# A change to a kernel

A Trainium2 kernel in Tile. Each change is traced through the code before it is run; then its result is given, and at the end why.

## The inputs

The reference program's inputs, by name, type and shape:

~~~text
x: float32 [4, 512, 512]
ctx_512: float32 [4, 512, 128]
L0_xattn_q_norm_w: float32 [512]
L0_xattn_k_norm_w: float32 [128]
L0_xattn_w_out: float32 [512, 512]
L0_ffn_W_router: float32 [512, 8]
L0_ffn_W_gate: float32 [512, 1376]
L0_ffn_W_up: float32 [512, 1376]
L0_ffn_W_down: float32 [1376, 512]
L0_ffn_sA_gate: float32 [512, 8]
L0_ffn_sB_gate: float32 [8, 1376]
L0_ffn_sA_up: float32 [512, 8]
L0_ffn_sB_up: float32 [8, 1376]
L0_ffn_sA_down: float32 [1376, 8]
L0_ffn_sB_down: float32 [8, 512]
L0_ffn_A_gate: float32 [8, 512, 8]
L0_ffn_B_gate: float32 [8, 8, 1376]
L0_ffn_A_up: float32 [8, 512, 8]
L0_ffn_B_up: float32 [8, 8, 1376]
L0_ffn_A_down: float32 [8, 1376, 8]
L0_ffn_B_down: float32 [8, 8, 512]
L0_ffn_expert_bias: float32 [8]
L1_xattn_W_k: float32 [128, 128]
L1_xattn_b_k: float32 [128]
L1_xattn_ln_gamma: float32 [512]
L1_xattn_ln_beta: float32 [512]
L1_ffn_router_w: float32 [64, 512]
L1_ffn_w_gate: float32 [64, 512, 192]
L1_ffn_w_up: float32 [64, 512, 192]
L1_ffn_w_down: float32 [64, 192, 512]
~~~

## The kernel

This version passes the check below. Parts that the changes do not touch are left out, as marked.

~~~python
import math
from contextlib import ExitStack
import concourse.bass as bass
import concourse.tile as tile
from concourse import mybir
from concourse.masks import make_causal_mask, make_identity
from concourse._compat import with_exitstack
F32 = mybir.dt.float32
F32R = mybir.dt.float32r
BF16 = mybir.dt.bfloat16
F16 = mybir.dt.float16
I32 = mybir.dt.int32
AF = mybir.ActivationFunctionType
ALU = mybir.AluOpType
AX = mybir.AxisListType
P = 128
B, T, C = 4, 512, 512
CK = 128
NT = B * T // P
TB = T // P
NC = C // P
NG, NN, HD = 4, 4, 32
NE0, RANK, DFF = 8, 8, 1376
RE = RANK * NE0 + RANK
FCH = [(f, min(P, DFF - f)) for f in range(0, DFF, P)]
NE, TOPK, F, CAP = 64, 8, 192, 128
ROWS = B * T + CAP
TINY = 2.0**-126
XE = C + NE
GROUPS = [(0, 1, 2), (3, 4, 5), (6, 7, 8), (9, 10)]
WA = 104
AHEAD = 10
RZ = P - RE
@with_exitstack
def kernel_body(ctx: ExitStack, tc: tile.TileContext, a: dict, out: bass.AP):
    nc = tc.nc
    pool = lambda name, bufs, **kw: tc.tile_pool(name=name, bufs=bufs, **kw)
    PSUM = bass.MemoryType.PSUM
    cst = ctx.enter_context(pool("cst", 1))
    sm = ctx.enter_context(pool("sm", 4))
    dram = ctx.enter_context(pool("dram", 1, space=bass.MemoryType.DRAM))
    ident = cst.tile([P, P], F32, name="ident")
    make_identity(nc, ident)
    nhalf = cst.tile([P, 8], F32, name="nhalf")
    nc.gpsimd.memset(nhalf, -0.5)
    def rpow(dst, src, eps):
        n = src.shape[1]
        e = sm.tile([P, 8], F32, tag="rpow", name="rpow")
        nc.vector.tensor_scalar(e[:, :n], src, eps, None, ALU.add)
        nc.gpsimd.tensor_tensor(dst, e[:, :n], nhalf[:, :n], ALU.pow)
    def moments(src, n=1):
        mv = sm.tile([P, n, 2], F32, tag=f"mv{n}", name="mv")
        for i, s in enumerate(src):
            st = sm.tile([P, 6], F32, tag="st", name="st")
            nc.vector.bn_stats(st, s)
            nc.vector.bn_aggr(mv[:, i, :], st)
        return mv
    def split(hi, lo, src):
        nc.scalar.copy(hi, src)
        nc.vector.tensor_tensor(lo, src, hi.bitcast(F32), ALU.subtract)
    def products(to, left, right, start, stop):
        pairs = ((0, 0), (0, 1), (1, 0))
        for k, (m, n) in enumerate(pairs):
            nc.tensor.matmul(to, left[m], right[n], start=start and k == 0, stop=stop and k == 2)
    xd = [dram.tile([P, TB, C], F32, name=f"xd{b}") for b in range(B)]
    wp = ctx.enter_context(pool("wp", 1))
    su_ctx = ExitStack()
    su = su_ctx.enter_context(pool("su", 1))
    araw = su.tile([P, NC, WA + RE], F32, tag="araw", name="araw")
    nc.gpsimd.memset(araw[:, :, RE:WA], 0.0)
    nc.scalar.dma_start(araw[:, :, :RE], a["a_gate"].rearrange("(c p) r -> p c r", p=P))
    nc.scalar.dma_start(araw[:, :, 96:WA], a["L0_ffn_W_router"].rearrange("(c p) e -> p c e", p=P))
    nc.scalar.dma_start(araw[:, :, WA:], a["a_up"].rearrange("(c p) r -> p c r", p=P))
    A = wp.tile([P, 2, NC, WA + RE], F32R, name="A")
    split(A[:, 0], A[:, 1], araw)
    bs = dram.tile([2, 2, P, DFF], F32R, name="bs").bitcast(F32)
    for k, name in enumerate(("b_gate", "b_up")):
        braw = su.tile([RE, DFF], F32, tag="braw", name="braw")
        nc.scalar.dma_start(braw, a[name])
        bh = su.tile([RE, 2, DFF], F32R, tag="bh", name="bh")
        split(bh[:, 0], bh[:, 1], braw)
        bf = bh.bitcast(F32)
        nc.scalar.dma_start(bs[k, 0, :RE], bf[:, 0])
        nc.scalar.dma_start(bs[k, 0, RE:], bf[:RZ, 0])
        nc.scalar.dma_start(bs[k, 1, :RE], bf[:, 1])
        nc.scalar.dma_start(bs[k, 1, RE : 2 * RE - RZ], bf[RZ:, 0])
    bdr = su.tile([RE, C], F32, tag="bdr", name="bdr")
    nc.scalar.dma_start(bdr, a["b_down"])
    bd = wp.tile([RE, 2, C], F32R, name="bd")
    split(bd[:, 0], bd[:, 1], bdr)
    su_ctx.close()
    at = ExitStack()
    ap = at.enter_context(pool("ap", 1))
    pa = at.enter_context(pool("pa", 2, space=PSUM))
    PA_BUFS = {"s": 2, "st": 2, "av": 1, "den": 1, "tr": 2}
    def bank(tag):
        return pa.tile([P, 512], F32, tag=tag, name=f"ps_{tag}", bufs=PA_BUFS[tag])
    mask = ap.tile([P, 512], F32, name="mask")
    nc.gpsimd.memset(mask[:, : 512 - P], 0.0)
    make_causal_mask(nc, mask[:, 512 - P :], mask_val=-1e30)
    identb = ap.tile([P, P], BF16, name="identb")
    nc.vector.tensor_copy(identb, ident)
    maskT = ap.tile([P, P], BF16, name="maskT")
    nc.gpsimd.memset(maskT, 0.0)
# ... lines 105 to 107 left out
    sel = ap.tile([P, NG, HD], F32, name="sel")
    nc.gpsimd.memset(sel, 0.0)
    for g in range(NG):
        nc.gpsimd.memset(sel[:, g, g : g + 1], 1.0)
    rope = ap.tile([P, 2, TB, HD // 2], F32, name="rope")
    nc.sync.dma_start(rope, a["rope"].rearrange("s (i p) d -> p s i d", p=P))
    cos = ap.tile([P, TB, HD], F32, name="cos")
    sin = ap.tile([P, TB, HD], F32, name="sin")
    for s in range(2):
        half = slice(s * HD // 2, (s + 1) * HD // 2)
        nc.vector.tensor_copy(cos[:, :, half], rope[:, 0])
        nc.vector.tensor_scalar(sin[:, :, half], rope[:, 1], 2.0 * s - 1.0, None, ALU.mult)
    qw = ap.tile([P, C], F32, name="qw")
    nc.gpsimd.dma_start(qw, a["L0_xattn_q_norm_w"].partition_broadcast(P))
    nc.vector.tensor_scalar(qw, qw, 1.0 / math.sqrt(HD), None, ALU.mult)
    kw = ap.tile([P, CK], F32, name="kw")
    nc.gpsimd.dma_start(kw, a["L0_xattn_k_norm_w"].partition_broadcast(P))
    def roped(dst, src, cs, sn, dims):
        tmp = ap.tile([P, C], F32, tag="rtmp", name="rtmp")
        h2 = HD // 2
        s4 = src.rearrange("p (h s d) -> p h s d", s=2, d=h2)
        t4 = tmp.rearrange("p (h s d) -> p h s d", s=2, d=h2)
        for s in range(2):
            half = slice(s * h2, (s + 1) * h2)
            nc.gpsimd.tensor_tensor(dims(t4[:, :, s, :]), dims(s4[:, :, 1 - s, :]), sn(half), ALU.mult)
        view = lambda t: dims(t.rearrange("p (h d) -> p h d", d=HD))
        nc.vector.tensor_tensor(view(src), view(src), cs(slice(0, HD)), ALU.mult)
        nc.vector.tensor_tensor(dst, src, tmp, ALU.add)
    wo = None
    NH = NG * NN
    K4 = 3 * HD + 2
    state = {}
    def queries(b):
        rows = slice(b * T, (b + 1) * T)
        x = ap.tile([P, TB, C], F32, tag="x", name="x")
        nc.sync.dma_start(x, a["x"][rows, :].rearrange("(i p) c -> p i c", p=P))
        ct = ap.tile([P, TB, CK], F32, tag="ct", name="ct", bufs=3)
        nc.sync.dma_start(ct, a["ctx_512"][rows, :].rearrange("(i p) c -> p i c", p=P))
        sq = ap.tile([P, TB, CK], F32, tag="sq", name="sq")
        nc.vector.tensor_tensor(sq, ct, ct, ALU.mult)
        rk = sm.tile([P, TB], F32, tag="rk", name="rk")
        nc.vector.tensor_reduce(rk, sq, AX.X, ALU.add)
        nc.vector.tensor_scalar(rk, rk, 1.0 / CK, None, ALU.mult)
        rpow(rk, rk, 1e-5)
        kn = ap.tile([P, TB, CK], F32, tag="sq", name="kn")
        nc.gpsimd.tensor_tensor(kn, ct, rk.unsqueeze(2).to_broadcast([P, TB, CK]), ALU.mult)
        nc.gpsimd.tensor_tensor(kn, kn, kw.unsqueeze(1).to_broadcast([P, TB, CK]), ALU.mult)
        kr = ap.tile([P, TB * CK], F32, tag="kr", name="kr")
        per = lambda t: t.rearrange("p (i h) d -> p i h d", i=TB)
        roped(
            kr, kn.rearrange("p i c -> p (i c)"),
            lambda half: cos[:, :, half].unsqueeze(2).to_broadcast([P, TB, NG, half.stop - half.start]),
            lambda half: sin[:, :, half].unsqueeze(2).to_broadcast([P, TB, NG, half.stop - half.start]),
            per,
        )
        tr = bank("tr")
        for i in range(TB):
            nc.tensor.transpose(tr[:, i * P : (i + 1) * P], kr[:, i * P : (i + 1) * P], ident)
        kT = ap.tile([P, 2, T], F32R, tag="hl", name="kT", bufs=2)
        split(kT[:, 0], kT[:, 1], tr)
        k4 = ap.tile([K4, NG, T], F32R, tag="k4", name="k4", bufs=2)
        nc.gpsimd.memset(k4[3 * HD :].bitcast(F32), 1.0)
        kf, k4f = kT.bitcast(F32), k4.bitcast(F32)
        for g in range(NG):
            gs = slice(g * HD, (g + 1) * HD)
            for r, s in enumerate((0, 0, 1)):
                nc.sync.dma_start(k4f[r * HD : (r + 1) * HD, g, :], kf[gs, s, :])
        mv = moments([x[:, i, :] for i in range(TB)], TB)
        rstd = sm.tile([P, TB], F32, tag="rstd4", name="rstd4")
        rpow(rstd, mv[:, :, 1], 1e-5)
        fac = sm.tile([P, TB], F32, tag="fac", name="fac")
        nc.vector.tensor_tensor(fac, rstd, rstd, ALU.mult)
        nc.vector.tensor_tensor(fac, fac, mv[:, :, 1], ALU.mult)
        rpow(fac, fac, 1e-5)
        nc.vector.tensor_tensor(fac, fac, rstd, ALU.mult)
        nb = sm.tile([P, TB], F32, tag="nb4", name="nb4")
        nc.vector.scalar_tensor_tensor(nb, mv[:, :, 0], -1.0, fac, ALU.mult, ALU.mult)
        qr = ap.tile([P, TB, C], F32, tag="qr", name="qr")
        for i in range(TB):
            xq = ap.tile([P, C], F32, tag="xq", name="xq", bufs=2)
            nc.scalar.activation(xq, x[:, i, :], AF.Identity, bias=nb[:, i : i + 1], scale=fac[:, i : i + 1])
            nc.gpsimd.tensor_tensor(xq, xq, qw, ALU.mult)
            roped(
                qr[:, i, :], xq,
                lambda half: cos[:, i, half].unsqueeze(1).to_broadcast([P, NH, half.stop - half.start]),
                lambda half: sin[:, i, half].unsqueeze(1).to_broadcast([P, NH, half.stop - half.start]),
                lambda t: t,
            )
        state[b] = {"ct": ct, "k4": k4, "qr": qr}
    def turned_queries(b, g):
        qr = state[b]["qr"]
        tr = bank("tr")
        for i in range(TB):
            nc.tensor.transpose(tr[:, i * P : (i + 1) * P], qr[:, i, g * P : (g + 1) * P], ident)
        qT = ap.tile([P, 2, T], F32R, tag="hl", name="qT", bufs=2)
        split(qT[:, 0], qT[:, 1], tr)
        q4 = ap.tile([K4, NN, T], F32R, tag="q4", name="q4", bufs=4)
        qf, q4f = qT.bitcast(F32), q4.bitcast(F32)
        for n in range(NN):
            ns = slice(n * HD, (n + 1) * HD)
            for r, s in enumerate((0, 1, 0)):
                nc.sync.dma_start(q4f[r * HD : (r + 1) * HD, n, :], qf[ns, s, :])
        state[b, g] = {"q4": q4, "m": sm.tile([P, TB, NN], F32, tag="m", name="m"), "pt": {}}
    def maxima(b, g, n):
        st, k4 = state[b, g], state[b]["k4"]
        for i in range(TB):
            w = (i + 1) * P
            s = bank("s")
            nc.tensor.matmul(
                s[:, :w], st["q4"][: 3 * HD, n, i * P : w], k4[: 3 * HD, g, :w], start=True, stop=True
            )
            junk = ap.tile([P, 512], F32, tag="junk", name="junk")
            nc.vector.tensor_tensor_reduce(
                junk[:, :w], s[:, :w], mask[:, 512 - w :], 1.0, -3e38, ALU.add, ALU.max, st["m"][:, i, n : n + 1]
            )
    def below(b, g):
        st = state[b, g]
        hl = sm.tile([P, TB, 2, NN], F32R, tag="mhl", name="mhl")
        nc.vector.tensor_scalar(hl[:, :, 0, :], st["m"], -1.0, None, ALU.mult)
        nc.vector.scalar_tensor_tensor(
            hl[:, :, 1, :], st["m"], -1.0, hl[:, :, 0, :].bitcast(F32), ALU.mult, ALU.subtract
        )
        tr = bank("tr")
        hf = hl.bitcast(F32).rearrange("p i s n -> p i (s n)")
        for i in range(TB):
            nc.tensor.transpose(tr[: 2 * NN, i * P : (i + 1) * P], hf[:, i, :], ident)
        mT = ap.tile([2 * NN, T], F32R, tag="mT", name="mT", bufs=2)
        nc.scalar.copy(mT, tr[: 2 * NN, :])
        for s in range(2):
            nc.sync.dma_start(
                st["q4"].bitcast(F32)[3 * HD + s : 3 * HD + s + 1], mT.bitcast(F32)[s * NN : (s + 1) * NN, :]
            )
    koff = [0, 512, 1024, 896]
    def exponentials(b, g, n):
        st, k4 = state[b, g], state[b]["k4"]
        pt = ap.tile([P, 1280], F32, tag="pt", name="pt", bufs=8)
        for lo, hi, kcs in ((0, 512, (0,)), (512, 1024, (1, 3)), (1024, 1280, (2,))):
            s = bank("st")
            for kc in kcs:
                o, w = koff[kc] - lo, T - kc * P
                nc.tensor.matmul(
                    s[:, o : o + w], k4[:, g, kc * P : (kc + 1) * P], st["q4"][:, n, kc * P :], start=True, stop=False
                )
                nc.tensor.matmul(s[:, o : o + P], identb, maskT, start=False, stop=True)
            nc.scalar.activation(pt[:, lo:hi], s[:, : hi - lo], AF.Exp)
        st["pt"][n] = pt
    def weighted(b, g, kc):
        st, sb = state[b, g], state[b]
        if kc == 0:
            st["av"] = bank("av")
            if g == 0:
                sb["den"] = bank("den")
        for to, by in ((st["av"], sb["ct"][:, kc, g * HD : (g + 1) * HD]), (sb["den"], sel[:, g, :])):
            den = to is sb["den"]
            for n in range(NN):
                nc.tensor.matmul(
                    to[n * HD : (n + 1) * HD, kc * P :], by,
                    st["pt"][n][:, koff[kc] : koff[kc] + T - kc * P],
                    start=kc == 0 and (g == 0 or not den), stop=kc == TB - 1 and (g == NG - 1 or not den),
                )
        if kc == TB - 1:
            st["avs"] = ap.tile([P, T], F32, tag="avs", name="avs", bufs=4)
            nc.scalar.copy(st["avs"], st["av"])
            del st["pt"], st["av"]
    def outputs(b):
        sb = state[b]
        den = ap.tile([P, T], F32, tag="dens", name="dens")
        nc.scalar.copy(den, sb["den"])
        tr = bank("tr")
        for i in range(TB):
            nc.tensor.transpose(tr[:, i * P : (i + 1) * P], den[:, i * P : (i + 1) * P], ident)
        inv = sm.tile([P, TB, NG, NN], F32, tag="inv", name="inv")
        for i in range(TB):
            nc.vector.reciprocal(
                inv[:, i], tr[:, i * P : (i + 1) * P].rearrange("p (n r) -> p r n", r=HD)[:, :NG, :]
            )
        aT = ap.tile([P, 2, NG, T], F32R, tag="aT", name="aT")
        for g in range(NG):
            wide = ap.tile([P, TB, NN, HD], F32, tag="widei", name="widei")
            tr = bank("tr")
            for i in range(TB):
                nc.vector.tensor_copy(wide[:, i], inv[:, i, g, :].unsqueeze(2).to_broadcast([P, NN, HD]))
                nc.tensor.transpose(tr[:, i * P : (i + 1) * P], wide[:, i].rearrange("p n d -> p (n d)"), ident)
            avs = state[b, g]["avs"]
            nc.vector.tensor_tensor(avs, tr, avs, ALU.mult)
            split(aT[:, 0, g], aT[:, 1, g], avs)
        for i in range(TB):
            x = ap.tile([P, C], F32, tag="xr", name="xr", bufs=2)
            nc.sync.dma_start(x, a["x"][b * T + i * P : b * T + (i + 1) * P, :])
            po = bank("tr")
            for g in range(NG):
                products(
                    po, [aT[:, s, g, i * P : (i + 1) * P] for s in range(2)], [wo[:, s, g] for s in range(2)],
                    g == 0, g == NG - 1,
                )
            nc.vector.tensor_tensor(x, po, x, ALU.add)
            nc.sync.dma_start(xd[b][:, i, :], x)
    queries(0)
    wo = ap.tile([P, 2, NG, C], F32R, name="wo")
    for g in range(NG):
        wor = ap.tile([P, C], F32, tag="junk", name="wor")
        nc.sync.dma_start(wor, a["w_out"][g * P : (g + 1) * P, :])
        split(wo[:, 0, g], wo[:, 1, g], wor)
    steps = [(b, g) for b in range(B) for g in range(NG)]
    SA = 2
    turned_queries(*steps[0])
    for k in range(-SA, len(steps) + 1):
        m = k + SA
        if 0 <= m < len(steps) and steps[m][1] == 0 and steps[m][0] + 1 < B:
            queries(steps[m][0] + 1)
        if m + 1 < len(steps):
            turned_queries(*steps[m + 1])
        for n in range(NN):
            if 0 <= k - 1:
                weighted(*steps[k - 1], n)
            if 0 <= k < len(steps):
                exponentials(*steps[k], n)
            if m < len(steps):
                maxima(*steps[m], n)
        if m < len(steps):
            below(*steps[m])
        if 0 <= k - 1 and steps[k - 1][1] == NG - 1:
            outputs(steps[k - 1][0])
    at.close()
    l1 = ExitStack()
    xp = l1.enter_context(pool("xp", 2, side="right"))
    lp = l1.enter_context(pool("lp", 1, side="right"))
    ps = ctx.enter_context(pool("ps", 2, space=PSUM))
    ff = ExitStack()
    fp = ff.enter_context(pool("fp", 1))
    PS_BUFS = {"gu": 3, "zd": 1, "po": 2, "l1": 2}
    def bank(tag):
        return ps.tile([P, 512], F32, tag=tag, name=f"ps_{tag}", bufs=PS_BUFS[tag])
    def transposed(dst, src, tag):
        tr = bank(tag)
        for c in range(NC):
            nc.tensor.transpose(tr[:, c * P : (c + 1) * P], src[:, c * P : (c + 1) * P], ident)
        split(dst[:, 0], dst[:, 1], tr.rearrange("p (c t) -> p c t", t=P))
    eb = fp.tile([P, NE0], F32, name="eb")
    nc.gpsimd.dma_start(eb, a["L0_ffn_expert_bias"].partition_broadcast(P))
    lower = fp.tile([P, NE0, NE0], F32, name="lower")
    nc.gpsimd.memset(lower, 0.0)
    for e in range(1, NE0):
        nc.gpsimd.memset(lower[:, e, :e], 1.0)
    wscr = [dram.tile([P, 2, 2, NC, P], F32R, name=f"wscr{j}") for j in range(len(FCH))]
    dscr = [dram.tile([P, 2, C + RE], F32R, name=f"dscr{j}") for j in range(len(FCH))]
    raws = {}
    def raw_tile(j):
        raws[j] = lp.tile([P, TB * XE], F32, tag="xe", name="raw") if j % 2 else lp.tile([P, 2 * NC * T], F32, tag="lT", name="raw")
    def wide(b, j):
        f, n = FCH[j]
        w = fp.tile([P, 2, 2, NC, P], F32R, tag="w", name="w", bufs=2)
        bw = fp.tile([P, 2, 2, P], F32R, tag="bw", name="bw", bufs=2)
        if b == 0:
            raw = raws[j][:, : 2 * NC * P].rearrange("p (k c f) -> p k c f", k=2, c=NC)
            for k, name in enumerate(("L0_ffn_W_gate", "L0_ffn_W_up")):
                nc.sync.dma_start(
                    raw[:, k, :, :n], a[name][:, f : f + n].rearrange("(c p) f -> p c f", p=P)
                )
            for k in range(2):
                split(w[:, 0, k, :, :n], w[:, 1, k, :, :n], raw[:, k, :, :n])
            nc.sync.dma_start(wscr[j].bitcast(F32)[:, :, :, :, :n], w.bitcast(F32)[:, :, :, :, :n])
        else:
            nc.sync.dma_start(w.bitcast(F32)[:, :, :, :, :n], wscr[j].bitcast(F32)[:, :, :, :, :n])
        bwf = bw.bitcast(F32)
        nc.sync.dma_start(bwf[:, :, 0, :n], bs[:, 0, :, f : f + n].rearrange("k p f -> p k f"))
        k1 = 2 * RE - RZ
        nc.sync.dma_start(bwf[:k1, :, 1, :n], bs[:, 1, :k1, f : f + n].rearrange("k p f -> p k f"))
        return w, bw
    def down(b, j):
        f, n = FCH[j]
        d = fp.tile([P, 2, C + RE], F32R, tag="d", name="d", bufs=4)
        if b == 0:
            raw = raws[j][:, 2 * NC * P : 2 * NC * P + C + RE]
            nc.sync.dma_start(raw[:n, :C], a["L0_ffn_W_down"][f : f + n, :])
            nc.sync.dma_start(raw[:n, C:], a["a_down"][f : f + n, :])
            split(d[:n, 0], d[:n, 1], raw[:n])
            nc.sync.dma_start(dscr[j].bitcast(F32)[:n], d.bitcast(F32)[:n])
        else:
            nc.sync.dma_start(d.bitcast(F32)[:n], dscr[j].bitcast(F32)[:n])
        return d
    def normed(b):
        x = xp.tile([P, TB, C], F32, tag="x", name="x")
        nc.scalar.dma_start(x, xd[b])
        hT = fp.tile([P, 2, NC, T], F32R, tag="hT", name="hT")
        mv = moments([x[:, i, :] for i in range(TB)], TB)
        r = sm.tile([P, TB], F32, tag="rstd4", name="rstd4")
        rpow(r, mv[:, :, 1], 1e-5)
        for i in range(TB):
            h = lp.tile([P, C], F32, tag="h", name="h", bufs=2)
            nc.vector.tensor_scalar(h, x[:, i, :], mv[:, i, 0:1], r[:, i : i + 1], ALU.subtract, ALU.mult)
            transposed(hT[:, :, :, i * P : (i + 1) * P], h, "l1")
        return x, hT
    def ranks(lgT):
        lg = bank("zd")
        for i in range(TB):
            nc.tensor.transpose(
                lg[:, i * NE0 : (i + 1) * NE0], lgT[96:WA, i * P : (i + 1) * P], ident[96:WA, 96:WA]
            )
        shape = [P, TB * NE0, NE0]
        s = sm.tile([P, TB, NE0], F32, tag="s", name="s")
        nc.scalar.activation(s.rearrange("p i e -> p (i e)"), lg[:, : TB * NE0], AF.Sigmoid)
        bi = sm.tile([P, TB, NE0], F32, tag="bi", name="bi")
        nc.vector.tensor_tensor(bi, s, eb.unsqueeze(1).to_broadcast([P, TB, NE0]), ALU.add)
        gt = fp.tile(shape, F32, tag="gt", name="gt")
        eq = fp.tile(shape, F32, tag="eq", name="eq")
# ... lines 414 to 421 left out
        w = sm.tile([P, TB, NE0], F32, tag="w", name="w")
# ... lines 423 to 427 left out
        den = sm.tile([P, TB], F32, tag="den", name="den")
# ... lines 429 to 431 left out
        we = fp.tile([P, TB, RE], F32, tag="we", name="we")
        nc.gpsimd.memset(we[:, :, RE - RANK :], 1.0 / RANK)
        tr = bank("zd")
# ... lines 435 to 441 left out
        wT = fp.tile([RE, T], F32, tag="wT", name="wT")
        nc.scalar.copy(wT, tr[:RE, :])
        return wT
    def feed_forward(b, x, hT):
        zs = []
        for lo, hi in ((0, WA), (WA, WA + RE)):
# ... lines 448 to 454 left out
        lgT = fp.tile([WA, T], F32, tag="lgT", name="lgT")
        nc.scalar.copy(lgT[96:WA, :], zs[0][96:WA, :])
        wT = ranks(lgT)
        z0 = fp.tile([P, 2, T], F32R, tag="z0", name="z0")
        z1 = fp.tile([P, 2, T], F32R, tag="z1", name="z1")
        zl = fp.tile([RE, 2, T], F32R, tag="zl", name="zl")
        for k in range(2):
            zf = fp.tile([RE, T], F32, tag="zf", name="zf")
# ... lines 463 to 466 left out
        k1 = 2 * RE - RZ
# ... lines 468 to 470 left out
        for group in GROUPS:
            hids, ds = {}, {}
            for j in group:
# ... lines 474 to 489 left out
                sg = fp.tile([P, T], F32, tag="sg", name="sg", bufs=2)
                nc.scalar.activation(sg[:n, :], gu[0][:n, :], AF.Silu)
                nc.vector.tensor_tensor(sg[:n, :], gu[1][:n, :], sg[:n, :], ALU.mult)
                hid = fp.tile([P, 2, T], F32R, tag="hid", name="hid", bufs=4)
# ... lines 494 to 499 left out
            if last in group:
                zf = fp.tile([RE, T], F32, tag="zf", name="zf")
                nc.vector.tensor_tensor(zf, zd[:RE, :], wT, ALU.mult)
                zw = fp.tile([RE, 2, T], F32R, tag="zw", name="zw")
# ... lines 504 to 516 left out
    def loaded(shape, src, name):
        raw = lp.tile(shape, F32, name=name)
        nc.scalar.dma_start(raw, src)
        return raw
    def halves(raw, shape, name):
        t = lp.tile([shape[0], 2] + shape[1:], F32R, name=name)
        split(t[:, 0], t[:, 1], raw)
        return t
# ... lines 525 to 527 left out
    gam = lp.tile([P, T], F32, name="gam")
    nc.gpsimd.dma_start(gam, a["L1_xattn_ln_gamma"].partition_broadcast(P))
    bet = lp.tile([P, T], F32, name="bet")
    nc.gpsimd.dma_start(bet, a["L1_xattn_ln_beta"].partition_broadcast(P))
    def counted(shape, pattern, base, mult, name, dtype=F32):
        i = lp.tile(shape, I32, tag="cnt_i", name="cnt_i")
        nc.gpsimd.iota(i, pattern=pattern, base=base, channel_multiplier=mult)
        t = lp.tile(shape, dtype, name=name)
        nc.vector.tensor_copy(t, i)
        return t
# ... lines 538 to 542 left out
    ones = lp.tile([P, P], BF16, name="ones")
    nc.gpsimd.memset(ones, 1.0)
    upto = lp.tile([P, P], BF16, name="upto")
# ... lines 546 to 548 left out
    count = lp.tile([P, NE], BF16, name="count")
    nc.gpsimd.memset(count, 0.0)
    got = lp.tile([CAP, NE], F32, name="got")
    nc.gpsimd.memset(got, 0.0)
    table = dram.tile([ROWS, XE], F32, name="table")
    zero = lp.tile([P, TB, XE], F32, tag="xe", name="zero")
# ... lines 555 to 557 left out
    def layer1(b, x):
        rows = slice(b * T, (b + 1) * T)
        cb = lp.tile([P, TB, CK], F32, tag="cb", name="cb")
        nc.scalar.dma_start(cb, a["ctx_512"][rows, :].rearrange("(i p) c -> p i c", p=P))
        tr = bank("l1")
        for i in range(TB):
            nc.tensor.transpose(tr[:, i * P : (i + 1) * P], cb[:, i, :], ident)
        cT = lp.tile([CK, 2, T], F32R, tag="cT", name="cT")
# ... lines 566 to 568 left out
        kvf = lp.tile([CK, T], F32, tag="kvf", name="kvf")
        nc.scalar.activation(kvf, pk, AF.Identity, bias=bcol)
        kvT = lp.tile([CK, 2, T], F32R, tag="kvT", name="kvT")
        split(kvT[:, 0], kvT[:, 1], kvf)
        tr = bank("l1")
        for i in range(TB):
            nc.tensor.transpose(tr[:, i * P : (i + 1) * P], kvf[:, i * P : (i + 1) * P], ident)
        kv = lp.tile([P, 2, TB, CK], F32R, tag="kv", name="kv")
        split(kv[:, 0], kv[:, 1], tr.rearrange("p (i d) -> p i d", d=CK))
        hT = lp.tile([P, 2, NC, T], F32R, tag="lT", name="lT")
        mv = moments([x[:, i, :] for i in range(TB)], TB)
        r = sm.tile([P, TB], F32, tag="rstd4", name="rstd4")
        rpow(r, mv[:, :, 1], 1e-5)
        for i in range(TB):
            h = lp.tile([P, C], F32, tag="h", name="h", bufs=2)
            nc.vector.tensor_scalar(h, x[:, i, :], mv[:, i, 0:1], r[:, i : i + 1], ALU.subtract, ALU.mult)
            transposed(hT[:, :, :, i * P : (i + 1) * P], h, "l1")
        po = bank("l1")
        for c in range(NC):
            products(po, [kv[:, s, c] for s in range(2)], [hT[:, s, c] for s in range(2)], c == 0, c == NC - 1)
        of = lp.tile([CK, T], F32, tag="kvf", name="of")
        nc.scalar.mul(of, po, C ** -0.5)
        oT = lp.tile([CK, 2, T], F32R, tag="cT", name="oT")
        split(oT[:, 0], oT[:, 1], of)
        xe = lp.tile([P, TB, XE], F32, tag="xe", name="xe")
        mv2 = sm.tile([P, TB, 2], F32, tag="mv2", name="mv2")
        for i in range(TB):
# ... lines 596 to 600 left out
            rstd = sm.tile([P, 1], F32, tag="rstd", name="rstd")
            rpow(rstd, mv[:, 0, 1:2], 1e-6)
            nb = sm.tile([P, 1], F32, tag="nb", name="nb")
            nc.vector.tensor_scalar(nb, mv[:, 0, 0:1], rstd, -1.0, ALU.mult, ALU.mult)
            s = lp.tile([P, T], F32, tag="s", name="s", bufs=2)
            nc.scalar.activation(s, sim, AF.Identity, bias=nb, scale=rstd)
            nc.gpsimd.tensor_tensor(s, s, gam, ALU.mult)
            mx = sm.tile([P, 1], F32, tag="mx", name="mx")
            nc.vector.tensor_tensor_reduce(s, s, bet, 1.0, -3e38, ALU.add, ALU.max, mx)
            nmx = sm.tile([P, 1], F32, tag="nmx", name="nmx")
            nc.vector.tensor_scalar(nmx, mx, -1.0, None, ALU.mult)
            tot = sm.tile([P, 1], F32, tag="tot", name="tot")
# ... lines 613 to 615 left out
            st = sm.tile([P, 6], F32, tag="st", name="st")
# ... lines 617 to 619 left out
        hT = lp.tile([P, 2, NC, T], F32R, tag="lT", name="lT")
        r = sm.tile([P, TB], F32, tag="rstd4", name="rstd4")
# ... lines 622 to 631 left out
        lgT = lp.tile([NE, T], F32, tag="kvf", name="lgT")
        nc.scalar.copy(lgT, lg[:NE, :])
        tr = bank("l1")
        for i in range(TB):
            nc.tensor.transpose(tr[:, i * NE : (i + 1) * NE], lgT[:, i * P : (i + 1) * P], ident[:NE, :NE])
        tr = tr[:, : TB * NE].rearrange("p (i e) -> p i e", e=NE)
        wide4 = lambda t: t.unsqueeze(2).to_broadcast([P, TB, NE])
        mx = sm.tile([P, TB], F32, tag="mx4", name="mx4")
        nc.vector.tensor_reduce(mx, tr, AX.X, ALU.max)
        pe = lp.tile([P, TB, NE], F32, tag="pe", name="pe")
        nc.vector.tensor_tensor(pe, tr, wide4(mx), ALU.subtract)
        nc.scalar.activation(pe, pe, AF.Exp)
        tot = sm.tile([P, TB], F32, tag="tot4", name="tot4")
# ... lines 645 to 648 left out
        m8 = sm.tile([P, TB, TOPK], F32, tag="m8", name="m8")
        rest = lp.tile([P, TB, NE], F32, tag="rest", name="rest")
# ... lines 651 to 653 left out
        den = sm.tile([P, TB], F32, tag="den4", name="den4")
# ... lines 655 to 660 left out
        ch = lp.tile([P, TB, NE], BF16, tag="ch", name="ch")
# ... lines 662 to 670 left out
        key = lp.tile([P, TB, NE], F32, tag="key", name="key")
# ... lines 672 to 675 left out
        k8 = sm.tile([P, TB, TOPK], F32, tag="k8", name="k8")
        for i in range(TB):
            nc.vector.max(k8[:, i, :], key[:, i, :])
        e8 = sm.tile([P, TB, TOPK], F32, tag="e8", name="e8")
        nc.vector.tensor_scalar(e8, k8, 100.5, 1.0 / 256, ALU.subtract, ALU.mult)
        nc.vector.tensor_scalar(e8, e8, 1.5 * 2.0**23, 1.5 * 2.0**23, ALU.add, ALU.subtract)
        p8 = sm.tile([P, TB, TOPK], F32, tag="p8", name="p8")
        nc.vector.scalar_tensor_tensor(p8, e8, -256.0, k8, ALU.mult, ALU.add)
        put = bank("l1")
        for i in range(TB):
            at_slot = lp.tile([P, TOPK, CAP], F16, tag="at_slot", name="at_slot")
# ... lines 687 to 690 left out
            of_expert = lp.tile([P, TOPK, NE], F16, tag="of_expert", name="of_expert", bufs=2)
# ... lines 692 to 696 left out
            for k in range(TOPK):
                nc.tensor.matmul(
                    put[:, :NE], at_slot[:, k, :], of_expert[:, k, :],
                    start=(i == 0 and k == 0), stop=(i == TB - 1 and k == TOPK - 1),
                )
        nc.vector.tensor_tensor(got, put[:, :NE], got, ALU.add)
    FH = F // 2
    def weights(e):
        gu = mw.tile([P, 2, NC, F], F32, tag="gu", name="gu")
        d = mw.tile([FH, 2, C], F32, tag="d", name="d")
        nc.sync.dma_start(gu[:, 0], a["L1_ffn_w_gate"][e].rearrange("(p c) f -> p c f", c=NC))
        nc.sync.dma_start(gu[:, 1], a["L1_ffn_w_up"][e].rearrange("(p c) f -> p c f", c=NC))
        nc.sync.dma_start(d, a["L1_ffn_w_down"][e].rearrange("(c p) o -> p c o", c=2))
        return gu, d
    xh = normed(0)
    for b in range(B):
        feed_forward(b, *xh)
        x = xh[0]
        if b + 1 < B:
            xh = normed(b + 1)
        else:
            ff.close()
            mw = ctx.enter_context(pool("mw", AHEAD, reuse_waits="tile"))
            ws = [weights(e) for e in range(AHEAD)]
        layer1(b, x)
    fill = sm.tile([CAP, NE], F32, tag="fill", name="fill", bufs=1)
    nc.vector.tensor_scalar(fill, got, 0.5, empty, ALU.is_lt, ALU.mult)
    idx = cst.tile([CAP, NE], I32, name="idx")
    nc.vector.scalar_tensor_tensor(idx, got, -1.0, fill, ALU.add, ALU.add)
    l1.close()
    mo = ctx.enter_context(pool("mo", 2, side="right"))
    def gather(e):
        xg = mo.tile([CAP, XE], F32, tag="xg", name="xg", bufs=4)
        nc.gpsimd.indirect_dma_start(
            out=xg, out_offset=None, in_=table,
            in_offset=bass.IndirectOffsetOnAxis(ap=idx[:, e : e + 1], axis=0),
        )
        return xg
    def splits(gu, d):
        w = mo.tile([P, 2, 2, NC, F], F32R, tag="w", name="w")
        split(w[:, 0], w[:, 1], gu)
        wd = mo.tile([FH, 2, 2, C], F32R, tag="wd", name="wd", bufs=3)
        nc.gpsimd.tensor_scalar(wd[:, 0], d, 1.0, 1.0, ALU.mult, ALU.mult)
        nc.vector.tensor_tensor(wd[:, 1], d, wd[:, 0].bitcast(F32), ALU.subtract)
        return w, wd
    def turned(xg):
        tr = bank("l1")
        xv = xg[:, :C].rearrange("s (p c) -> s c p", c=NC)
        for c in range(NC):
            nc.tensor.transpose(tr[:, c * P : (c + 1) * P], xv[:, c, :], ident)
        xT = mo.tile([P, 2, NC, CAP], F32R, tag="xT", name="xT")
        split(xT[:, 0], xT[:, 1], tr.rearrange("p (c s) -> p c s", s=CAP))
        return xT
    def hidden(xT, w):
        m = bank("gu")[:, : 2 * F].rearrange("s (k f) -> s k f", f=F)
        for c in range(NC):
            products(m, [xT[:, s, c] for s in range(2)], [w[:, s, :, c, :] for s in range(2)], c == 0, c == NC - 1)
        h = mo.tile([CAP, F], F32, tag="hm", name="hm")
        nc.scalar.activation(h, m[:, 0], AF.Silu)
        nc.vector.tensor_tensor(h, m[:, 1], h, ALU.mult)
        return h
    def turned_hidden(h):
        tr = bank("zd")
        for c in range(2):
            nc.tensor.transpose(tr[:FH, c * P : (c + 1) * P], h[:, c * FH : (c + 1) * FH], ident)
        hT = mo.tile([FH, 2, 2, CAP], F32R, tag="hmT", name="hmT")
        split(hT[:, 0], hT[:, 1], tr[:FH, : 2 * CAP].rearrange("p (c s) -> p c s", s=CAP))
        return hT
    def result(e, xg, hT, wd):
        po = bank("po")
        for c in range(2):
            products(po, [hT[:, s, c] for s in range(2)], [wd[:, s, c] for s in range(2)], c == 0, c == 1)
        y = mo.tile([CAP, C], F32, tag="y", name="y")
        nc.scalar.mul(y, po, xg[:, C + e : C + e + 1])
        nc.gpsimd.indirect_dma_start(
            out=out, out_offset=bass.IndirectOffsetOnAxis(ap=idx[:, e : e + 1], axis=0),
            in_=y, in_offset=None, compute_op=ALU.add,
        )
# ... lines 775 to 790 left out
_INS = [
# ... lines 792 to 796 left out
def kernel(**inputs):
# ... lines 798 to 808 left out
    for n in ("gate", "up", "down"):
        A, Bm = v[f"L0_ffn_A_{n}"], v[f"L0_ffn_B_{n}"]
        A = A.transpose(1, 0, 2).reshape(A.shape[1], NE0 * RANK)
        v[f"a_{n}"] = np.concatenate([A, v[f"L0_ffn_sA_{n}"]], axis=1)
        v[f"b_{n}"] = np.concatenate([Bm.reshape(NE0 * RANK, -1), v[f"L0_ffn_sB_{n}"]], axis=0)
    inv = np.float32(1.0) / np.float32(10000.0) ** (np.arange(0, HD, 2, dtype=np.float32) / np.float32(HD))
# ... lines 815 to 818 left out
    for name in _INS:
        x = np.ascontiguousarray(v[name])
        arrays[f"in_{name}_dram"] = x
        args[name] = nc.dram_tensor(f"in_{name}_dram", x.shape, _mybir.dt.from_np(x.dtype), kind="ExternalInput").ap()
    o = nc.dram_tensor("out_0_dram", (ROWS, C), F32, kind="ExternalOutput").ap()
# ... lines 824 to 828 left out
~~~

## The check

Each version is built for the chip and then run in the instruction-level simulator with its race detector on. The run must end, and the outputs must be finite and agree with the reference within bounds. A version can fail by a data race, a semaphore race, a deadlock, NaN or inf, wrong values, a read of memory that it has not written, or a refusal by the build. The simulator fills memory that was never written with NaN and refuses most reads of bytes that still belong to an earlier tile. Tile gives a tile its slot at its first write; tiles of one tag take their slots in the order in which the code first writes them, while other ready work may be reordered; a deadlock over slots is found when the kernel is built.

## Change 1, to the kernel above

~~~diff
--- before.py
+++ after.py
@@ -64,38 +64,13 @@
             nc.tensor.matmul(to, left[m], right[n], start=start and k == 0, stop=stop and k == 2)
     xd = [dram.tile([P, TB, C], F32, name=f"xd{b}") for b in range(B)]
     wp = ctx.enter_context(pool("wp", 1))
-    su_ctx = ExitStack()
-    su = su_ctx.enter_context(pool("su", 1))
-    araw = su.tile([P, NC, WA + RE], F32, tag="araw", name="araw")
-    nc.gpsimd.memset(araw[:, :, RE:WA], 0.0)
-    nc.scalar.dma_start(araw[:, :, :RE], a["a_gate"].rearrange("(c p) r -> p c r", p=P))
-    nc.scalar.dma_start(araw[:, :, 96:WA], a["L0_ffn_W_router"].rearrange("(c p) e -> p c e", p=P))
-    nc.scalar.dma_start(araw[:, :, WA:], a["a_up"].rearrange("(c p) r -> p c r", p=P))
-    A = wp.tile([P, 2, NC, WA + RE], F32R, name="A")
-    split(A[:, 0], A[:, 1], araw)
-    bs = dram.tile([2, 2, P, DFF], F32R, name="bs").bitcast(F32)
-    for k, name in enumerate(("b_gate", "b_up")):
-        braw = su.tile([RE, DFF], F32, tag="braw", name="braw")
-        nc.scalar.dma_start(braw, a[name])
-        bh = su.tile([RE, 2, DFF], F32R, tag="bh", name="bh")
-        split(bh[:, 0], bh[:, 1], braw)
-        bf = bh.bitcast(F32)
-        nc.scalar.dma_start(bs[k, 0, :RE], bf[:, 0])
-        nc.scalar.dma_start(bs[k, 0, RE:], bf[:RZ, 0])
-        nc.scalar.dma_start(bs[k, 1, :RE], bf[:, 1])
-        nc.scalar.dma_start(bs[k, 1, RE : 2 * RE - RZ], bf[RZ:, 0])
-    bdr = su.tile([RE, C], F32, tag="bdr", name="bdr")
-    nc.scalar.dma_start(bdr, a["b_down"])
-    bd = wp.tile([RE, 2, C], F32R, name="bd")
-    split(bd[:, 0], bd[:, 1], bdr)
-    su_ctx.close()
     at = ExitStack()
-    ap = at.enter_context(pool("ap", 1))
+    ap = at.enter_context(pool("ap", 1, reuse_waits="tile"))
     pa = at.enter_context(pool("pa", 2, space=PSUM))
     PA_BUFS = {"s": 2, "st": 2, "av": 1, "den": 1, "tr": 2}
     def bank(tag):
         return pa.tile([P, 512], F32, tag=tag, name=f"ps_{tag}", bufs=PA_BUFS[tag])
-    mask = ap.tile([P, 512], F32, name="mask")
+    mask = ap.tile([P, 512], BF16, name="mask")
     nc.gpsimd.memset(mask[:, : 512 - P], 0.0)
     make_causal_mask(nc, mask[:, 512 - P :], mask_val=-1e30)
     identb = ap.tile([P, P], BF16, name="identb")
@@ -139,7 +114,7 @@
     state = {}
     def queries(b):
         rows = slice(b * T, (b + 1) * T)
-        x = ap.tile([P, TB, C], F32, tag="x", name="x")
+        x = ap.tile([P, TB, C], F32, tag="x", name="x", bufs=2)
         nc.sync.dma_start(x, a["x"][rows, :].rearrange("(i p) c -> p i c", p=P))
         ct = ap.tile([P, TB, CK], F32, tag="ct", name="ct", bufs=3)
         nc.sync.dma_start(ct, a["ctx_512"][rows, :].rearrange("(i p) c -> p i c", p=P))
@@ -182,18 +157,17 @@
         nc.vector.tensor_tensor(fac, fac, rstd, ALU.mult)
         nb = sm.tile([P, TB], F32, tag="nb4", name="nb4")
         nc.vector.scalar_tensor_tensor(nb, mv[:, :, 0], -1.0, fac, ALU.mult, ALU.mult)
-        qr = ap.tile([P, TB, C], F32, tag="qr", name="qr")
-        for i in range(TB):
-            xq = ap.tile([P, C], F32, tag="xq", name="xq", bufs=2)
-            nc.scalar.activation(xq, x[:, i, :], AF.Identity, bias=nb[:, i : i + 1], scale=fac[:, i : i + 1])
+        for i in range(TB):
+            xq = x[:, i, :]
+            nc.scalar.activation(xq, xq, AF.Identity, bias=nb[:, i : i + 1], scale=fac[:, i : i + 1])
             nc.gpsimd.tensor_tensor(xq, xq, qw, ALU.mult)
             roped(
-                qr[:, i, :], xq,
+                xq, xq,
                 lambda half: cos[:, i, half].unsqueeze(1).to_broadcast([P, NH, half.stop - half.start]),
                 lambda half: sin[:, i, half].unsqueeze(1).to_broadcast([P, NH, half.stop - half.start]),
                 lambda t: t,
             )
-        state[b] = {"ct": ct, "k4": k4, "qr": qr}
+        state[b] = {"ct": ct, "k4": k4, "qr": x}
     def turned_queries(b, g):
         qr = state[b]["qr"]
         tr = bank("tr")
@@ -207,7 +181,7 @@
             ns = slice(n * HD, (n + 1) * HD)
             for r, s in enumerate((0, 1, 0)):
                 nc.sync.dma_start(q4f[r * HD : (r + 1) * HD, n, :], qf[ns, s, :])
-        state[b, g] = {"q4": q4, "m": sm.tile([P, TB, NN], F32, tag="m", name="m"), "pt": {}}
+        state[b, g] = {"q4": q4, "m": sm.tile([P, TB, NN], F32, tag="m", name="m"), "pt": {}, "sum": {}}
     def maxima(b, g, n):
         st, k4 = state[b, g], state[b]["k4"]
         for i in range(TB):
@@ -216,7 +190,7 @@
             nc.tensor.matmul(
                 s[:, :w], st["q4"][: 3 * HD, n, i * P : w], k4[: 3 * HD, g, :w], start=True, stop=True
             )
-            junk = ap.tile([P, 512], F32, tag="junk", name="junk")
+            junk = ap.tile([P, 512], BF16, tag="junk", name="junk")
             nc.vector.tensor_tensor_reduce(
                 junk[:, :w], s[:, :w], mask[:, 512 - w :], 1.0, -3e38, ALU.add, ALU.max, st["m"][:, i, n : n + 1]
             )
@@ -251,90 +225,127 @@
                 nc.tensor.matmul(s[:, o : o + P], identb, maskT, start=False, stop=True)
             nc.scalar.activation(pt[:, lo:hi], s[:, : hi - lo], AF.Exp)
         st["pt"][n] = pt
+        sm_ = ap.tile([P, T - P], F32, tag="sum", name="sum", bufs=6)
+        nc.gpsimd.tensor_tensor(sm_, pt[:, P:T], pt[:, T : 2 * T - P], ALU.add)
+        for kc in (2, 3):
+            o = (kc - 1) * P
+            nc.gpsimd.tensor_tensor(sm_[:, o:], sm_[:, o:], pt[:, koff[kc] : koff[kc] + T - kc * P], ALU.add)
+        st["sum"][n] = sm_
     def weighted(b, g, kc):
         st, sb = state[b, g], state[b]
         if kc == 0:
             st["av"] = bank("av")
-            if g == 0:
-                sb["den"] = bank("den")
-        for to, by in ((st["av"], sb["ct"][:, kc, g * HD : (g + 1) * HD]), (sb["den"], sel[:, g, :])):
-            den = to is sb["den"]
-            for n in range(NN):
-                nc.tensor.matmul(
-                    to[n * HD : (n + 1) * HD, kc * P :], by,
-                    st["pt"][n][:, koff[kc] : koff[kc] + T - kc * P],
-                    start=kc == 0 and (g == 0 or not den), stop=kc == TB - 1 and (g == NG - 1 or not den),
-                )
+        for n in range(NN):
+            nc.tensor.matmul(
+                st["av"][n * HD : (n + 1) * HD, kc * P :], sb["ct"][:, kc, g * HD : (g + 1) * HD],
+                st["pt"][n][:, koff[kc] : koff[kc] + T - kc * P], start=kc == 0, stop=kc == TB - 1,
+            )
         if kc == TB - 1:
             st["avs"] = ap.tile([P, T], F32, tag="avs", name="avs", bufs=4)
             nc.scalar.copy(st["avs"], st["av"])
-            del st["pt"], st["av"]
-    def outputs(b):
+    def summed(b, g):
+        st, sb = state[b, g], state[b]
+        if g == 0:
+            sb["den"] = bank("den")
+        for lo, hi in ((0, P), (P, T)):
+            for n in range(NN):
+                by = st["pt"][n][:, :P] if lo == 0 else st["sum"][n]
+                nc.tensor.matmul(
+                    sb["den"][n * HD : (n + 1) * HD, lo:hi], sel[:, g, :], by,
+                    start=g == 0 and lo == 0, stop=g == NG - 1 and hi == T
+                )
+        del st["pt"], st["av"], st["sum"]
+    def inverses(b):
         sb = state[b]
-        den = ap.tile([P, T], F32, tag="dens", name="dens")
+        den = ap.tile([P, T], F32, tag="sq", name="dens")
         nc.scalar.copy(den, sb["den"])
         tr = bank("tr")
         for i in range(TB):
             nc.tensor.transpose(tr[:, i * P : (i + 1) * P], den[:, i * P : (i + 1) * P], ident)
-        inv = sm.tile([P, TB, NG, NN], F32, tag="inv", name="inv")
-        for i in range(TB):
-            nc.vector.reciprocal(
-                inv[:, i], tr[:, i * P : (i + 1) * P].rearrange("p (n r) -> p r n", r=HD)[:, :NG, :]
-            )
-        aT = ap.tile([P, 2, NG, T], F32R, tag="aT", name="aT")
+        sb["inv"] = sm.tile([P, TB, NG, NN], F32, tag="inv", name="inv")
+        nc.vector.reciprocal(
+            sb["inv"], tr.rearrange("p (i n r) -> p i r n", i=TB, r=HD)[:, :, :NG, :]
+        )
+        sb["aT"] = ap.tile([P, 2, NG, T], F32R, tag="aT", name="aT")
+    def scaled(b, g):
+        sb = state[b]
+        inv = ap.tile([P, TB, NN, HD], F32, tag="kr", name="inv")
+        nc.scalar.copy(inv, sb["inv"][:, :, g, :].unsqueeze(3).to_broadcast([P, TB, NN, HD]))
+        tr = bank("tr")
+        for i in range(TB):
+            nc.tensor.transpose(tr[:, i * P : (i + 1) * P], inv[:, i].rearrange("p n d -> p (n d)"), ident)
+        avs = state[b, g]["avs"]
+        nc.vector.tensor_tensor(avs, tr, avs, ALU.mult)
+        split(sb["aT"][:, 0, g], sb["aT"][:, 1, g], avs)
+    def output(b, i):
+        aT = state[b]["aT"]
+        x = ap.tile([P, C], F32, tag="xr", name="xr", bufs=2)
+        nc.sync.dma_start(x, a["x"][b * T + i * P : b * T + (i + 1) * P, :])
+        po = bank("tr")
         for g in range(NG):
-            wide = ap.tile([P, TB, NN, HD], F32, tag="widei", name="widei")
-            tr = bank("tr")
-            for i in range(TB):
-                nc.vector.tensor_copy(wide[:, i], inv[:, i, g, :].unsqueeze(2).to_broadcast([P, NN, HD]))
-                nc.tensor.transpose(tr[:, i * P : (i + 1) * P], wide[:, i].rearrange("p n d -> p (n d)"), ident)
-            avs = state[b, g]["avs"]
-            nc.vector.tensor_tensor(avs, tr, avs, ALU.mult)
-            split(aT[:, 0, g], aT[:, 1, g], avs)
-        for i in range(TB):
-            x = ap.tile([P, C], F32, tag="xr", name="xr", bufs=2)
-            nc.sync.dma_start(x, a["x"][b * T + i * P : b * T + (i + 1) * P, :])
-            po = bank("tr")
-            for g in range(NG):
-                products(
-                    po, [aT[:, s, g, i * P : (i + 1) * P] for s in range(2)], [wo[:, s, g] for s in range(2)],
-                    g == 0, g == NG - 1,
+            products(
+                po, [aT[:, s, g, i * P : (i + 1) * P] for s in range(2)], [wo[:, s, g] for s in range(2)],
+                g == 0, g == NG - 1,
+            )
+        nc.vector.tensor_tensor(x, po, x, ALU.add)
+        nc.sync.dma_start(xd[b][:, i, :], x)
+    A = wp.tile([P, 2, NC, WA + RE], F32R, name="A")
+    bd = wp.tile([RE, 2, C], F32R, name="bd")
+    def low_ranks():
+        for c in range(0, NC, 2):
+            raw = ap.tile([P, 2, WA + RE], F32, tag="kr", name="araw")
+            nc.gpsimd.memset(raw[:, :, RE:96], 0.0)
+            for lo, n, name in ((0, RE, "a_gate"), (96, NE0, "L0_ffn_W_router"), (WA, RE, "a_up")):
+                nc.sync.dma_start(
+                    raw[:, :, lo : lo + n], a[name][c * P : (c + 2) * P, :].rearrange("(c p) r -> p c r", p=P)
                 )
-            nc.vector.tensor_tensor(x, po, x, ALU.add)
-            nc.sync.dma_start(xd[b][:, i, :], x)
+            split(A[:, 0, c : c + 2], A[:, 1, c : c + 2], raw)
+        raw = ap.tile([RE, C], F32, tag="kr", name="bdr")
+        nc.sync.dma_start(raw, a["b_down"])
+        split(bd[:, 0], bd[:, 1], raw)
     queries(0)
     wo = ap.tile([P, 2, NG, C], F32R, name="wo")
     for g in range(NG):
-        wor = ap.tile([P, C], F32, tag="junk", name="wor")
+        wor = ap.tile([P, C], F32, tag="xr", name="wor", bufs=2)
         nc.sync.dma_start(wor, a["w_out"][g * P : (g + 1) * P, :])
         split(wo[:, 0, g], wo[:, 1, g], wor)
     steps = [(b, g) for b in range(B) for g in range(NG)]
     SA = 2
+    late = []
     turned_queries(*steps[0])
-    for k in range(-SA, len(steps) + 1):
+    for k in range(-SA, len(steps) + 4):
         m = k + SA
         if 0 <= m < len(steps) and steps[m][1] == 0 and steps[m][0] + 1 < B:
             queries(steps[m][0] + 1)
         if m + 1 < len(steps):
             turned_queries(*steps[m + 1])
+        if k == 0:
+            low_ranks()
         for n in range(NN):
-            if 0 <= k - 1:
-                weighted(*steps[k - 1], n)
+            if m < len(steps):
+                maxima(*steps[m], n)
             if 0 <= k < len(steps):
                 exponentials(*steps[k], n)
-            if m < len(steps):
-                maxima(*steps[m], n)
+            if 0 <= k - 1 < len(steps):
+                weighted(*steps[k - 1], n)
+            if late:
+                late.pop(0)()
         if m < len(steps):
             below(*steps[m])
-        if 0 <= k - 1 and steps[k - 1][1] == NG - 1:
-            outputs(steps[k - 1][0])
+        if 0 <= k - 1 < len(steps):
+            summed(*steps[k - 1])
+            b, g = steps[k - 1]
+            if g == NG - 1:
+                late = [lambda b=b: inverses(b)]
+                late += [lambda b=b, g=g: scaled(b, g) for g in range(NG)]
+                late += [lambda b=b, i=i: output(b, i) for i in range(TB)]
     at.close()
     l1 = ExitStack()
-    xp = l1.enter_context(pool("xp", 2, side="right"))
-    lp = l1.enter_context(pool("lp", 1, side="right"))
-    ps = ctx.enter_context(pool("ps", 2, space=PSUM))
+    xp = l1.enter_context(pool("xp", 2, side="right", reuse_waits="tile"))
+    lp = l1.enter_context(pool("lp", 1, side="right", reuse_waits="tile"))
+    ps = ctx.enter_context(pool("ps", 2, space=PSUM, reuse_waits="tile"))
     ff = ExitStack()
-    fp = ff.enter_context(pool("fp", 1))
+    fp = ff.enter_context(pool("fp", 1, reuse_waits="tile"))
     PS_BUFS = {"gu": 3, "zd": 1, "po": 2, "l1": 2}
     def bank(tag):
         return ps.tile([P, 512], F32, tag=tag, name=f"ps_{tag}", bufs=PS_BUFS[tag])
@@ -350,6 +361,7 @@
     for e in range(1, NE0):
         nc.gpsimd.memset(lower[:, e, :e], 1.0)
     wscr = [dram.tile([P, 2, 2, NC, P], F32R, name=f"wscr{j}") for j in range(len(FCH))]
+    bscr = [dram.tile([P, 2, 2, P], F32R, name=f"bscr{j}") for j in range(len(FCH))]
     dscr = [dram.tile([P, 2, C + RE], F32R, name=f"dscr{j}") for j in range(len(FCH))]
     raws = {}
     def raw_tile(j):
@@ -370,9 +382,19 @@
         else:
             nc.sync.dma_start(w.bitcast(F32)[:, :, :, :, :n], wscr[j].bitcast(F32)[:, :, :, :, :n])
         bwf = bw.bitcast(F32)
-        nc.sync.dma_start(bwf[:, :, 0, :n], bs[:, 0, :, f : f + n].rearrange("k p f -> p k f"))
         k1 = 2 * RE - RZ
-        nc.sync.dma_start(bwf[:k1, :, 1, :n], bs[:, 1, :k1, f : f + n].rearrange("k p f -> p k f"))
+        if b == 0:
+            raw = fp.tile([RE, 2, P], F32, tag="braw", name="braw", bufs=2)
+            for k, name in enumerate(("b_gate", "b_up")):
+                nc.sync.dma_start(raw[:, k, :n], a[name][:, f : f + n])
+            split(bw[:RE, :, 0, :n], bw[:RE, :, 1, :n], raw[:, :, :n])
+            nc.sync.dma_start(bwf[RE:, :, 0, :n], bwf[:RZ, :, 0, :n])
+            nc.sync.dma_start(bwf[RE:k1, :, 1, :n], bwf[RZ:RE, :, 0, :n])
+            nc.sync.dma_start(bscr[j].bitcast(F32)[:k1, :, :, :n], bwf[:k1, :, :, :n])
+            nc.sync.dma_start(bscr[j].bitcast(F32)[k1:, :, 0, :n], bwf[k1:, :, 0, :n])
+        else:
+            nc.sync.dma_start(bwf[:k1, :, :, :n], bscr[j].bitcast(F32)[:k1, :, :, :n])
+            nc.sync.dma_start(bwf[k1:, :, 0, :n], bscr[j].bitcast(F32)[k1:, :, 0, :n])
         return w, bw
     def down(b, j):
         f, n = FCH[j]
@@ -724,7 +746,7 @@
     idx = cst.tile([CAP, NE], I32, name="idx")
     nc.vector.scalar_tensor_tensor(idx, got, -1.0, fill, ALU.add, ALU.add)
     l1.close()
-    mo = ctx.enter_context(pool("mo", 2, side="right"))
+    mo = ctx.enter_context(pool("mo", 2, side="right", reuse_waits="tile"))
     def gather(e):
         xg = mo.tile([CAP, XE], F32, tag="xg", name="xg", bufs=4)
         nc.gpsimd.indirect_dma_start(
~~~

### Trace

1. The hunks in order.
 - Setup: removes pool `su`, `araw`, `bs` and `bdr`. `ap` gains `reuse_waits="tile"`, and `mask` becomes BF16.
 - `queries`: `x` gets bufs=2; `xq` is a slice of `x`, roped in place; `qr` is `x`.
 - `maxima`: `junk` becomes BF16. `exponentials`: new tag `sum`, bufs=6, shape [128, 384].
 - `weighted` keeps only `av`; new `summed` fills the `den` bank.
 - `outputs` becomes `inverses`, `scaled` and `output`, with tags `sq`, `kr`, `aT`, `xr`. `low_ranks` uses tag `kr`; `wor` uses `xr`.
 - The loop runs to k=19 with the list `late`.
 - Later pools gain `reuse_waits`; `wide` builds `bw` through `braw` and `bscr`.

2. Does the in-place rope lose data? `moments` reads `x` before the activation rewrites it. In `roped`, `tmp` takes the swapped halves of `src` on GpSimd, then VectorE scales `src` in place, then `dst = src + tmp`. Tile orders the write after the GpSimd read through its access history. The residual needs raw x, and `output` loads it again from `a["x"]`.

3. Slots of `x`. `queries(b+1)` runs at k=4b-2, and the last reader of x(b), `turned_queries(b, 3)`, runs at m=4b+2, k=4b. x(b+2) is asked for at k=4b+2, after that reader. At most two tiles are live, and bufs=2 covers them.

4. Is the pre-summed denominator right? `koff = [0, 512, 1024, 896]`. Key chunk 1 sits at 512:896 for queries 128:512, which matches `pt[:, T : 2 * T - P]` added to `pt[:, P:T]`. kc=2: o=128, 1024:1280, width 256. kc=3: o=256, 896:1024, width 128. All widths agree. Queries 0:128 see only chunk 0, taken from `pt[:, :P]`. GpSimd reads and writes only SBUF here.

5. PSUM flags of `den`. For g=0, lo=0, each n has `start` true, on its own quadrant n*32. The Trainium skill's PSUM page says such a matmul clears the bits of the whole bank in those quadrants, so the following 128:512 matmul without start overwrites, and g=1..3 add. In each quadrant the 0:128 matmul is coded first, and matmuls complete in program order. No second start arrives before the batch ends. The missing stop on 0:128 has no hardware effect according to the same page. All 128 rows by 512 columns get written; rows r >= 4 hold zeros from `sel` and are skipped by `[:, :, :NG, :]`.

6. Does `sum` with six slots deadlock? In iteration k, sums of step k-1 (four) are live until `summed(k-1)` at the end, while step k asks for four more. sum(k,2) therefore waits on `summed(k-1)`, which comes later in the code. That call needs pt and sum of step k-1 plus the `den` bank, nothing of sum(k,2). PE work between is `weighted(k-1)`, maxima and exponentials of step k, and these need pt slots, not sums. At k=1: sums 0,1 take slots 5,6; sum(1,2) waits; `summed(0)` is ready because all sums of step 0 are written. Then the slots free. The same holds inductively at k=8. The wait is not part of a cycle.

7. Slots of `pt`. In iteration k, tiles of k-1 and k make eight; those of k-2 are released by `summed(k-2)` at the end of iteration k-1. bufs=8 suffices.

8. `den` and `late`. Batch 0 ends at k=4, so `late` gets 1+4+4 = 9 calls. k=5 runs `inverses` and `scaled` 0..2, k=6 runs `scaled` 3 and `output` 0..2, k=7 runs `output` 3. `summed(1, 0)`, which rewrites `den`, stands at the end of k=5, after the copy in `inverses`. The last batch sets `late` at k=16 and drains over k=17, 18, 19; `len(steps) + 4` = 20 covers it.

9. `avs`, bufs=4. avs(1,0) is first written at k=5, n=3; `scaled(0, 0)` popped at n=1 frees its slot. At k=6, n=3, avs(1,1) follows `scaled(0, 1)` at k=5, n=2. The same spacing repeats, so every release precedes its request.

10. Tag `kr`, one slot of 2048 bytes: keys, `inv` [4,4,32] F32 = 2048, `araw` 2*176*4 = 1408, `bdr` 2048. At k=6, `queries(3)` takes it before `scaled(0, 3)`; each tenant's last reader is coded before the next first write. Tag `sq` with `dens` likewise: `queries` and `inverses` never interleave.

11. k4 has two slots, and `queries(b+1)` asks for a third at k=4b-2 while `exponentials` of batch b-1 continue to k=4b-1. Could the new GpSimd sums close a loop? exp(4b-1) needs pt slots freed by `summed(4b-3)`, whose sums were coded in iteration 4b-3, ahead of that `queries`. Nothing it needs lies behind the new k4 tile, so the wait resolves.

12. `low_ranks`: memset covers columns 72:96, DMAs cover 0:72, 96:104 and 104:176. No column of `raw` stays unwritten. The four chunks of A arrive at c=0 and c=2, and `bd` is split from `b_down` rows 0:72.

13. `scaled` copies with a zero-step innermost dim on ScalarE: three free dims, SBUF to SBUF. `reciprocal` reads one PSUM operand of shape [128,4,4,4]. Both fit the engine access rules of the PSUM page.

14. BF16 `mask` and `junk`: -1e30 is within bf16 range. The running maximum goes to `st["m"]`, still F32, and the ALU computes in fp32. Any small error in m would cancel between numerator and denominator. Whether the builder objects to a bf16 main output beside an F32 maximum is not stated by the Trainium skill; the accumulated operand itself is not narrow.

15. `wide`, b=0: RE=72, RZ=56, k1=88. Rows 72:128 of half 0 come from rows 0:56, rows 72:88 of half 1 from rows 56:72 of half 0: the layout the removed `bs` held. Source and destination are disjoint. `bscr` receives 0:88 both halves and 88:128 half 0, and exactly these are read back for b>0. The DRAM tile gives Tile the store-to-load order that the Trainium skill's DMA page requires from a semaphore. The last chunk has n=96, used consistently.

16. Space: in `ap`, +8192 (x), +9216 (sum), -8192 (qr), -4096 (xq), -2048 (dens), -2048 (widei), -2048 (mask, junk) is a decrease. `fp` grows by 2*1024 = 2048 bytes; its full total cannot be formed because parts of feed_forward, ranks and layer1 are left out. PSUM stays 2+2+1+1+2 = 8 banks.

17. Weighing: no fault was found in the printed lines. The riskiest new access is the third `sum` tile of a step, closed by `summed(*steps[k - 1])` depending only on earlier sums. Residual risks are a build check on BF16 `junk`, `fp` space and the pools' `reuse_waits`. The forecast is that the version passes.

Verdict before the run: it passes the check (chance of passing: 77 in 100).

### Result

The version passed the check.

## Why change 1 passed

A near version produced NaN or inf:

~~~text
NonfiniteError: xd3_73 has 65536 nan elements, 25%
~~~

From that version to this one:

~~~diff
--- before.py
+++ after.py
@@ -314,5 +314,5 @@
     late = []
     turned_queries(*steps[0])
-    for k in range(-SA, len(steps) + 3):
+    for k in range(-SA, len(steps) + 4):
         m = k + SA
         if 0 <= m < len(steps) and steps[m][1] == 0 and steps[m][0] + 1 < B:
~~~

The place shown to break is the end of the pipelined loop. `late` is filled when `g == NG - 1` and holds 1 + 4 + 4 = 9 calls: `inverses`, four `scaled`, four `output`. Only `late.pop(0)()` empties it, once per `n`, so four per iteration.

For the last batch it is filled at the end of k=16. k=17 runs `inverses` and `scaled` 0 to 2; k=18 runs `scaled` 3 and `output` 0 to 2; k=19 runs `output(3, 3)`. `for k in range(-SA, len(steps) + 4)` ends at k=19, so the queue is empty in time.

The near version's `len(steps) + 3` ends at k=18, and the ninth call is dropped. Then nothing writes `xd[3][:, 3, :]`: 128 × 512 = 65536 of 128 × 4 × 512 = 262144 elements, 25%. That is the message's count, and the simulator fills unwritten memory with NaN. `xd3_73` is likely `xd[3]`, which `normed(3)` loads.

Earlier batches need no extra trips: batch 0 fills the list at k=4 and empties it at k=7, one iteration before the next fill at the end of k=8. The rule, that every deferred call must be popped before the loop ends, comes from the code; the message confirms the missing quarter. What a chip would read there is not run.

The trace in hindsight. Step 8 decided it: it counted the nine calls and closed the tail with "`len(steps) + 4` = 20 covers it", which the near version's run confirms.

Step 17 is false in "depending only on earlier sums": `summed` also reads `st["pt"][n][:, :P]` and `sel` and needs the `den` bank; step 6 lists all of these but `sel`. The wait still resolves. Step 17 also ranked the third `sum` tile as riskiest, while the demonstrated break is the loop bound of step 8.

The pass settles the open doubts for the checker: BF16 `junk` in step 14, the `fp` space of step 16, which rested on left-out lines, and `reuse_waits`, named as a residual risk in step 17. The slot waits of steps 6 and 11 did not deadlock. Step 6 misstates the PE work between: in iteration k `maxima` runs for step k + 2, on banks of tag `s`, and the calls of `late` and the transposes of `below` stand there too. None of that work reads a sum of step k, so its conclusion holds.

To carry over. When work is moved into a queue drained a fixed number of calls per loop trip, count the calls after the last fill against the trips left, and check that the final call, here `output(3, 3)`, still runs.
